# Start-up order of the two-layer kernel: weight and input loads, stack and value initialisation, first two batch preparations, per-expert weight streaming

A Trainium2 kernel in raw Bass, reviewed for correctness before it was run.

## The reference

~~~python
import numpy as np
import jax
import jax.numpy as jnp
def _softmax(x, axis=-1):
    return jax.nn.softmax(x, axis=axis)
def _gelu(x):
    return jax.nn.gelu(x, approximate=True)
def _silu(x):
    return jax.nn.silu(x)
def _sigmoid(x):
    return jax.nn.sigmoid(x)
def _layernorm(x, axis=-1, eps=1e-05):
    m = jnp.mean(x, axis=axis, keepdims=True)
    v = jnp.var(x, axis=axis, keepdims=True)
    return (x - m) / jnp.sqrt(v + eps)
def _scatter_add(tgt, idx, src, axis=0):
    return tgt.at[idx].add(src)
def _segment_sum(src, seg, n):
    return jax.ops.segment_sum(src, seg, n)
kernel_name = 'mk_seq_preln_d2_jaxref_r8_92dc67'
def setup_inputs(seed: int=0):
    np.random.seed(seed)
    _w = jnp.asarray
    def _L0_attn_setup():
        import jax, jax.numpy as jnp
        import numpy as np
        B, S, DIN, DIM = (1, 512, 128, 128)
        NH, NKV = (16, 4)
        HD = DIM // NH
        GS = NH // NKV
        key = jax.random.key(seed)
        ks = jax.random.split(key, 5)
        def w(k, shape, fan_in):
            return jax.random.normal(k, shape, jnp.float32) * fan_in ** (-0.5)
        return {'x': jax.random.normal(ks[0], (B, S, DIN), jnp.float32), 'wq': w(ks[1], (DIM, DIN), DIN), 'wk': w(ks[2], (NKV * HD, DIN), DIN), 'wv': w(ks[3], (NKV * HD, DIN), DIN), 'wo': w(ks[4], (DIM, DIM), DIM)}
    _L0_attn_in = _L0_attn_setup()
    def _L0_ffn_setup():
        import jax, jax.numpy as jnp
        import numpy as np
        B, S, DIM, FFN, E = (4, 256, 128, 512, 8)
        key = jax.random.key(seed)
        k0, k1, k2, k3 = jax.random.split(key, 4)
        scale = 0.02
        return {'hidden_states': jax.random.normal(k0, (B, S, DIM), jnp.float32), 'router_w': jax.random.normal(k1, (DIM, E), jnp.float32) * scale, 'router_b': jnp.zeros((E,), jnp.float32), 'w1': jax.random.normal(k2, (E, DIM, 2 * FFN), jnp.float32) * scale, 'w2': jax.random.normal(k3, (E, FFN, DIM), jnp.float32) * scale}
    _L0_ffn_in = _L0_ffn_setup()
    def _L1_attn_setup():
        import jax, jax.numpy as jnp
        import numpy as np
        D_MODEL = 128
        N_HEADS = 16
        HEAD_DIM = D_MODEL // N_HEADS
        KV_LATENT = 32
        LN_EPS = 1e-05
        def apply_rope(x):
            b, h, t, d = x.shape
            half = d // 2
            pos = jnp.arange(t, dtype=x.dtype)[:, None]
            inv_freq = 1.0 / 10000.0 ** (jnp.arange(half, dtype=x.dtype) / half)
            angles = pos * inv_freq[None, :]
            sin = jnp.sin(angles)[None, None]
            cos = jnp.cos(angles)[None, None]
            x1, x2 = (x[..., :half], x[..., half:])
            return jnp.concatenate([x1 * cos - x2 * sin, x1 * sin + x2 * cos], axis=-1)
        key = jax.random.key(seed)
        ks = jax.random.split(key, 6)
        d, L = (D_MODEL, KV_LATENT)
        s = 1.0 / np.sqrt(d)
        sl = 1.0 / np.sqrt(L)
        return {'x': jax.random.normal(ks[0], (2, 256, d), dtype=jnp.float32), 'W_q': jax.random.uniform(ks[1], (d, d), jnp.float32, -s, s), 'W_dkv': jax.random.uniform(ks[2], (d, L), jnp.float32, -s, s), 'W_uk': jax.random.uniform(ks[3], (L, d), jnp.float32, -sl, sl), 'W_uv': jax.random.uniform(ks[4], (L, d), jnp.float32, -sl, sl), 'W_o': jax.random.uniform(ks[5], (d, d), jnp.float32, -s, s), 'ln_gamma': jnp.ones((L,), jnp.float32), 'ln_beta': jnp.zeros((L,), jnp.float32)}
    _L1_attn_in = _L1_attn_setup()
    def _L1_ffn_setup():
        import jax, jax.numpy as jnp
        import numpy as np
        D, H, O, E, TOPK = (128, 512, 128, 8, 2)
        B, L = (2, 256)
        ROUTE_SCALE = 1.0
        key = jax.random.key(seed)
        ks = jax.random.split(key, 7)
        gb = float(np.sqrt(6.0 / (E + D)))
        return {'x': jax.random.normal(ks[0], (B, L, D), dtype=jnp.float32), 'gate_w': jax.random.uniform(ks[1], (E, D), jnp.float32, -gb, gb), 'gate_b': jnp.zeros((E,), jnp.float32), 'w1': jax.random.normal(ks[2], (E, D, H), jnp.float32) * 0.02, 'b1': jnp.zeros((E, H), jnp.float32), 'w2': jax.random.normal(ks[3], (E, H, O), jnp.float32) * 0.02, 'b2': jnp.zeros((E, O), jnp.float32)}
    _L1_ffn_in = _L1_ffn_setup()
    _d = {'L0_attn_x': _L0_attn_in['x'], 'L0_attn_wq': _L0_attn_in['wq'], 'L0_attn_wk': _L0_attn_in['wk'], 'L0_attn_wv': _L0_attn_in['wv'], 'L0_attn_wo': _L0_attn_in['wo'], 'L0_ffn_router_w': _L0_ffn_in['router_w'], 'L0_ffn_router_b': _L0_ffn_in['router_b'], 'L0_ffn_w1': _L0_ffn_in['w1'], 'L0_ffn_w2': _L0_ffn_in['w2'], 'L1_attn_W_q': _L1_attn_in['W_q'], 'L1_attn_W_dkv': _L1_attn_in['W_dkv'], 'L1_attn_W_uk': _L1_attn_in['W_uk'], 'L1_attn_W_uv': _L1_attn_in['W_uv'], 'L1_attn_W_o': _L1_attn_in['W_o'], 'L1_attn_ln_gamma': _L1_attn_in['ln_gamma'], 'L1_attn_ln_beta': _L1_attn_in['ln_beta'], 'L1_ffn_gate_w': _L1_ffn_in['gate_w'], 'L1_ffn_gate_b': _L1_ffn_in['gate_b'], 'L1_ffn_w1': _L1_ffn_in['w1'], 'L1_ffn_b1': _L1_ffn_in['b1'], 'L1_ffn_w2': _L1_ffn_in['w2'], 'L1_ffn_b2': _L1_ffn_in['b2']}
    _x0 = _d['L0_attn_x']
    _d['L0_attn_x'] = jax.random.normal(jax.random.fold_in(jax.random.key(seed), 1), (8, 512, 128), dtype=_x0.dtype)
    del _x0
    return _d
def reference(L0_attn_x, L0_attn_wq, L0_attn_wk, L0_attn_wv, L0_attn_wo, L0_ffn_router_w, L0_ffn_router_b, L0_ffn_w1, L0_ffn_w2, L1_attn_W_q, L1_attn_W_dkv, L1_attn_W_uk, L1_attn_W_uv, L1_attn_W_o, L1_attn_ln_gamma, L1_attn_ln_beta, L1_ffn_gate_w, L1_ffn_gate_b, L1_ffn_w1, L1_ffn_b1, L1_ffn_w2, L1_ffn_b2):
    def _L0_attn_ref(x, wq, wk, wv, wo):
        import jax, jax.numpy as jnp
        import numpy as np
        B, S, DIN, DIM = (1, 512, 128, 128)
        NH, NKV = (16, 4)
        HD = DIM // NH
        GS = NH // NKV
        b, s, _ = x.shape
        q = (x @ wq.T).reshape(b, s, NKV, GS, HD)
        k = (x @ wk.T).reshape(b, s, NKV, HD)
        v = (x @ wv.T).reshape(b, s, NKV, HD)
        scale = jnp.asarray(HD ** 0.5, x.dtype)
        att = jnp.einsum('bsgmd,btgd->bgmst', q, k) / scale
        causal = jnp.triu(jnp.ones((s, s), bool), 1)
        att = jnp.where(causal, -jnp.inf, att)
        att = jax.nn.softmax(att, axis=-1)
        ctx = jnp.einsum('bgmst,btgd->bsgmd', att, v).reshape(b, s, DIM)
        return ctx @ wo.T
    def _L0_ffn_ref(hidden_states, router_w, router_b, w1, w2):
        import jax, jax.numpy as jnp
        import numpy as np
        B, S, DIM, FFN, E = (4, 256, 128, 512, 8)
        b, s, d = hidden_states.shape
        x = hidden_states.reshape(-1, d)
        logits = x @ router_w + router_b
        route = jax.nn.softmax(logits, axis=1)
        max_prob = jnp.max(route, axis=1, keepdims=True)
        max_ind = jnp.argmax(route, axis=1)
        out = jnp.zeros_like(x)
        num_experts = w1.shape[0]
        for e in range(num_experts):
            h = x @ w1[e]
            a, g = jnp.split(h, 2, axis=1)
            y = jax.nn.silu(a) * g @ w2[e]
            out = jnp.where((max_ind == e)[:, None], y, out)
        out = out * max_prob
        return out.reshape(b, s, d)
    def _L1_attn_ref(x, W_q, W_dkv, W_uk, W_uv, W_o, ln_gamma, ln_beta):
        import jax, jax.numpy as jnp
        import numpy as np
        D_MODEL = 128
        N_HEADS = 16
        HEAD_DIM = D_MODEL // N_HEADS
        KV_LATENT = 32
        LN_EPS = 1e-05
        def apply_rope(x):
            b, h, t, d = x.shape
            half = d // 2
            pos = jnp.arange(t, dtype=x.dtype)[:, None]
            inv_freq = 1.0 / 10000.0 ** (jnp.arange(half, dtype=x.dtype) / half)
            angles = pos * inv_freq[None, :]
            sin = jnp.sin(angles)[None, None]
            cos = jnp.cos(angles)[None, None]
            x1, x2 = (x[..., :half], x[..., half:])
            return jnp.concatenate([x1 * cos - x2 * sin, x1 * sin + x2 * cos], axis=-1)
        b, t, _ = x.shape
        q = (x @ W_q).reshape(b, t, N_HEADS, HEAD_DIM).transpose(0, 2, 1, 3)
        lat = x @ W_dkv
        mu = jnp.mean(lat, axis=-1, keepdims=True)
        var = jnp.mean(jnp.square(lat - mu), axis=-1, keepdims=True)
        lat = (lat - mu) * jax.lax.rsqrt(var + LN_EPS) * ln_gamma + ln_beta
        k = (lat @ W_uk).reshape(b, t, N_HEADS, HEAD_DIM).transpose(0, 2, 1, 3)
        v = (lat @ W_uv).reshape(b, t, N_HEADS, HEAD_DIM).transpose(0, 2, 1, 3)
        q = apply_rope(q)
        k = apply_rope(k)
        scores = jnp.einsum('bhqd,bhkd->bhqk', q, k) / jnp.sqrt(jnp.float32(HEAD_DIM))
        causal = jnp.tril(jnp.ones((t, t), dtype=bool))
        scores = jnp.where(causal[None, None], scores, -jnp.inf)
        attn = jax.nn.softmax(scores, axis=-1)
        out = jnp.einsum('bhqk,bhkd->bhqd', attn, v)
        out = out.transpose(0, 2, 1, 3).reshape(b, t, D_MODEL)
        return out @ W_o
    def _L1_ffn_ref(x, gate_w, gate_b, w1, b1, w2, b2):
        import jax, jax.numpy as jnp
        import numpy as np
        D, H, O, E, TOPK = (128, 512, 128, 8, 2)
        B, L = (2, 256)
        ROUTE_SCALE = 1.0
        Bb, Ll, Dd = x.shape
        N = Bb * Ll
        x_flat = x.reshape(N, Dd)
        logits = x_flat @ gate_w.T + gate_b
        probs = jax.nn.softmax(logits * ROUTE_SCALE, axis=-1)
        topk_vals, topk_idx = jax.lax.top_k(probs, TOPK)
        dense_gate = jnp.zeros((N, E), probs.dtype).at[jnp.arange(N)[:, None], topk_idx].set(topk_vals)
        h = jax.nn.relu(jnp.einsum('nd,edh->neh', x_flat, w1) + b1)
        y = jnp.einsum('neh,eho->neo', h, w2) + b2
        out_flat = jnp.einsum('ne,neo->no', dense_gate, y)
        return out_flat.reshape(Bb, Ll, O)
    x = L0_attn_x
    x = x + _L0_attn_ref(_layernorm(x, axis=-1), L0_attn_wq, L0_attn_wk, L0_attn_wv, L0_attn_wo)
    x = x + _L0_ffn_ref(_layernorm(x, axis=-1), L0_ffn_router_w, L0_ffn_router_b, L0_ffn_w1, L0_ffn_w2)
    x = x + _L1_attn_ref(_layernorm(x, axis=-1), L1_attn_W_q, L1_attn_W_dkv, L1_attn_W_uk, L1_attn_W_uv, L1_attn_W_o, L1_attn_ln_gamma, L1_attn_ln_beta)
    x = x + _L1_ffn_ref(_layernorm(x, axis=-1), L1_ffn_gate_w, L1_ffn_gate_b, L1_ffn_w1, L1_ffn_b1, L1_ffn_w2, L1_ffn_b2)
    return x
_drawn_inputs = setup_inputs
def setup_inputs(seed=0):
    import zlib
    import numpy as np
    out = dict(_drawn_inputs(seed))
    spreads = {'L0_ffn_router_b': (0.0, 0.8),
     'L1_attn_ln_gamma': (1.0, 0.6),
     'L1_attn_ln_beta': (0.0, 0.747),
     'L1_ffn_gate_b': (0.0, 2.0),
     'L1_ffn_b1': (0.0, 2.0),
     'L1_ffn_b2': (0.0, 0.677)}
    factors = {'L0_ffn_router_w': 8.0,
     'L0_ffn_w1': 8.0,
     'L0_ffn_w2': 8.0,
     'L1_attn_W_q': 3.374,
     'L1_attn_W_uk': 3.405,
     'L1_ffn_gate_w': 2.688,
     'L1_ffn_w1': 7.191,
     'L1_ffn_w2': 2.84}
    for name, (base, spread) in spreads.items():
        noise = np.random.default_rng([zlib.crc32(name.encode()), seed]).standard_normal(out[name].shape)
        drawn = base * np.exp(spread * noise) if base else spread * noise
        out[name] = jnp.asarray(drawn.astype(out[name].dtype))
    for name, factor in factors.items():
        out[name] = (out[name] * factor).astype(out[name].dtype)
    return out
~~~

## The kernel before

This version passed the check below.

Parts that the change does not touch are left out, as marked.

~~~python
import concourse.bass as bass
from concourse import mybir
from contextlib import ExitStack
F32 = mybir.dt.float32
BF16 = mybir.dt.bfloat16
I32 = mybir.dt.int32
ALU = mybir.AluOpType
ACT = mybir.ActivationFunctionType
AX = mybir.AxisListType.X
P = 128
BATCHES, SEQ, DIM = 8, 512, 128
QT = SEQ // P
TILES = BATCHES * QT
HEADS, HD = 16, 8
KV0 = 4
LATENT = 32
EXPERTS = 8
FFN = 512
FCH = FFN // P
HALVES = 2
GB = BATCHES // HALVES
GT = GB * QT
TOPK = (1, 2)
SLOTS = tuple(GT * k + EXPERTS - 1 for k in TOPK)
MAXSLOTS = max(SLOTS)
EPS = 1e-5
SCALE = float(HD) ** -0.5
NEG = -3.0e38
VW = HD + 1
CW = 32
GROUPS = 6
RUNS_OF_Q = ((0, 3, 0, 0), (3, 2, 1, 0), (5, 1, 2, 0))
RUNS_OF_K = ((0, 3, 0, 1), (3, 2, 0, 1), (5, 1, 0, 0))
MAXROW = 96
UNITS = (((0, 0),), ((1, 0),), ((2, 0), (3, 256)))
C_ID, C_FIRST, C_ONE, C_RANK, C_THR, C_SLOT, C_HALF = 0, 128, 256, 264, 272, 288, 328
C_ALL = 332
# ... lines 38 to 40 left out
class Landed:
    def __init__(self, sem, value):
        self.sem, self.value = sem, value
class Queue:
    def __init__(self, sem):
        self.sem, self.steps, self.seen = sem, [], {}
    def wait(self, *points):
        for p in points:
# ... lines 49 to 52 left out
            if self.seen.get(key, -1) < at:
# ... lines 54 to 56 left out
                self.steps.append(p)
    def do(self, make):
        ticket = Ticket(self, len(self.steps))
        self.steps.append((ticket, make))
# ... lines 61 to 67 left out
    def emit(self, eng):
        for s in self.steps:
            if isinstance(s, Landed):
                eng.wait_ge(s.sem, s.value)
            elif isinstance(s, Ticket):
                eng.wait_ge(s.queue.sem, s.value)
            else:
                ins = s[1](eng)
                if s[0].used:
                    ins.then_inc(self.sem, 1)
class Stream:
    def __init__(self, sem):
        self.sem, self.sent = sem, 0
    def start(self, queue, make):
        queue.do(lambda e: make(e).then_inc(self.sem, 16))
        self.sent += 16
        return Landed(self.sem, self.sent)
# ... lines 85 to 89 left out
class Ring:
    def __init__(self, slots):
        self.slots, self.at = slots, -1
    def next(self):
# ... lines 94 to 97 left out
        return slot
def weave(main, steps, *sides):
    live = [[g, n, a, z, 0] for g, n, a, z in sides]
    def advance(s, upto):
# ... lines 102 to 116 left out
def two_layers(nc, d):
    ctx = ExitStack()
    with ctx:
        def sb(name, shape, dt=F32):
            return ctx.enter_context(nc.sbuf_tensor(name, shape, dt))
        def sem(name):
            return ctx.enter_context(nc.semaphore(name))
        pe, act, dve, pool, sp = (Queue(sem(n)) for n in ("pe_done", "act_done", "dve_done", "pool_done", "sp_done"))
        X = sb("X", [P, TILES, DIM])
# ... lines 126 to 150 left out
        VROW = HEADS * VW + CW - VW
# ... lines 152 to 164 left out
        gathered = Ring([Slot(sb(f"gathered{i}", [P, DIM])) for i in range(4)])
        gather_streams = [Stream(sem(f"gathered_sem{i}")) for i in range(4)]
        xn = Slot(sb("xn", [P, QT, DIM]))
        xn_t = Ring([Slot(sb(f"xn_t{i}", [P, SEQ])) for i in range(3)])
# ... lines 169 to 181 left out
        R = [sb(f"route{i}", [P, GT, EXPERTS]) for i in range(6)]
# ... lines 183 to 191 left out
        psum = ctx.enter_context(nc.psum_tensor("psum", [P, 8, SEQ], F32))
# ... lines 193 to 197 left out
        sorted_in = [nc.dram_tensor(f"sorted_in{g}", (MAXSLOTS * P, DIM), F32, kind="Internal").ap() for g in range(HALVES)]
        sorted_out = [nc.dram_tensor(f"sorted_out{g}", (MAXSLOTS * P, DIM), F32, kind="Internal").ap() for g in range(HALVES)]
        parts_out = {(n, i): nc.dram_tensor(f"{n}_parts{i}", (P, GROUPS, SEQ), BF16, kind="Internal").ap() for n in "qk" for i in range(2)}
        max_out = [nc.dram_tensor(f"max_parts_out{i}", (3, QT * HEADS, P), BF16, kind="Internal").ap() for i in range(2)]
        ident = consts[:, C_ID:C_ID + P]
        def mm(out, lhsT, rhs, start=True, stop=True):
            return pe.do(lambda e: e.matmul(out, lhsT, rhs, start=start, stop=stop))
        def transpose(out, in_, idn):
            return pe.do(lambda e: e.transpose(out, in_, idn))
        def func(out, in_, f, scale=1.0):
            return act.do(lambda e: e.activation(out, in_, f, scale=scale))
        def copy_a(out, in_):
            return func(out, in_, ACT.Copy)
        def copy_v(out, in_):
            return dve.do(lambda e: e.tensor_copy(out, in_))
        def tt(out, a, b, op, q=dve):
            return q.do(lambda e: e.tensor_tensor(out, a, b, op))
        def ts(out, a, s1, s2, op0, op1=ALU.bypass):
            return dve.do(lambda e: e.tensor_scalar(out, a, s1, s2, op0, op1))
        def stt(out, a, s, b, op0, op1):
            return dve.do(lambda e: e.scalar_tensor_tensor(out=out, in0=a, scalar=s, in1=b, op0=op0, op1=op1))
        def reduce(out, in_, op, negate=False):
            return dve.do(lambda e: e.tensor_reduce(out=out, in_=in_, axis=AX, op=op, negate=negate))
        def scan(out, keep, add):
            return dve.do(lambda e: e.tensor_tensor_scan(out, keep, add, 0.0, ALU.mult, ALU.add))
        def dma(stream, out, in_, q=sp):
            return stream.start(q, lambda e: e.dma_start(out, in_))
        load_x = [Stream(sem(f"load_x{b}")) for b in range(BATCHES)]
        x_ready = [None] * BATCHES
        x_view = d["x"].rearrange("b (t p) d -> b p t d", p=P)
        load_c = Stream(sem("load_consts"))
        load_a = Stream(sem("load_attention_weights"))
        load_w = Stream(sem("load_expert_weights"))
        def load_batch(b):
            x_ready[b] = dma(load_x[b], X[:, QT * b:QT * b + QT, :], x_view[b])
        load_batch(0)
        dma(load_c, consts[:, :], d["consts"])
        got_consts = dma(load_c, scratch[:, 0:2 * P], d["masks"])
        for out, in_ in ((wq0[:, :], d["wq0"]), (wkv0[:, 0, :], d["wk0"]), (wkv0[:, 1, :], d["wv0"]), (wo0[:, :], d["wo0"])):
            got_attention = dma(load_a, out, in_)
        load_batch(1)
        got_attention1 = None
        load_a1 = Stream(sem("load_attention1_weights"))
        for out, in_ in ((router[0][:, :], d["router0"]), (router[1][:, :], d["router1"]),
                         (router_b[:, 0, :], d["router_b0"].partition_broadcast(P)),
                         (router_b[:, 1, :], d["router_b1"].partition_broadcast(P)),
                         (wq1[:, :], d["wq1"]), (wq1_sw[:, :], d["wq1_sw"]), (wo1[:, :], d["wo1"]), (wdkv[:, :], d["wdkv"]),
                         (wu1[:, 0, :], d["wuk"]), (wu1[:, 1, :], d["wuk_sw"]), (wu1[:, 2, :], d["wuv"]),
                         (ln_gb[:, 0, :], d["ln_gamma"].partition_broadcast(P)),
                         (ln_gb[:, 1, :], d["ln_beta"].partition_broadcast(P)),
                         (b2_all[:, :, :], d["b2"].rearrange("e n -> (e n)").partition_broadcast(P).rearrange("p (e n) -> p e n", e=EXPERTS)),
                         (cos_t[:, :], d["cos"]), (sin_t[:, :], d["sin"])):
            got_attention1 = dma(load_a1, out, in_)
        for b in range(2, BATCHES):
            load_batch(b)
        def load_layer0_experts():
            for e in range(EXPERTS):
                dma(load_w, w1[0][:, e, :], d["w1_0"][e])
            return dma(load_w, w2[0].rearrange("p e (c n) -> p e c n", c=FCH), d["w2_0"].rearrange("e (c p) n -> p e c n", p=P))
        PAIR_OF_ONES = 1.0 + 0x3F80 / 2.0 ** 23
        stacks_set = [[], []]
        def set_stacks(i, q):
            q.do(lambda e: e.memset(q_stack[i][:, :, :].bitcast(F32), 0.0))
            z = q.do(lambda e: e.memset(k_stack[i][:, :, :].bitcast(F32), 0.0))
            q.wait(z)
            stacks_set[i] = [q.do(lambda e: e.memset(k_stack[i][MAXROW:P, :, :].bitcast(F32), PAIR_OF_ONES))]
        for i in range(3):
            values_set = pool.do(lambda e, i=i: e.memset(values[i][:, :, :], 1.0))
        pool.wait(values_set)
        set_stacks(0, pool)
        pool.wait(*stacks_set[0])
        zeroed = pool.do(lambda e: e.memset(xn_half[:, :, :], 0.0))
        dve.wait(got_consts)
        copy_v(ident_bf[:, :], ident)
        copy_v(mask_bf[:, :], scratch[:, 0:P])
        dve.do(lambda e: e.memset(ones_bf[:, :], 1.0))
        bf_ready = copy_v(tri_bf[:, :], scratch[:, P:2 * P])
        for slot in expd.slots:
            slot.freed = [bf_ready]
        for q in (pe, act, pool, sp):
            q.wait(got_consts)
        pe.wait(bf_ready)
        act.wait(values_set)
        def fill_with_zeros():
            zero_fill = Stream(sem("zero_fill"))
            sp.wait(zeroed)
            for g in range(HALVES):
                for s in range(0, MAXSLOTS, GT):
                    n = min(GT, MAXSLOTS - s)
                    filled = dma(zero_fill, sorted_in[g][s * P:(s + n) * P, :].rearrange("(t p) d -> p t d", p=P), xn_half[:, 0:n, :])
            for s in xn_half_slots:
                s.free(filled)
            return filled
        def row_stats(src):
            s = ln_small.next()
            st, mv, ve, rs = s.ap[:, :, 0:6], s.ap[:, :, 6:8], s.ap[:, :, 8:9], s.ap[:, :, 9:10]
            dve.wait(*s.freed)
            for t in range(QT):
                a = dve.do(lambda e, t=t, rows=src(t): e.bn_stats(st[:, t, :], rows))
            dve.wait(a)
            for t in range(QT):
                a = dve.do(lambda e, t=t: e.bn_aggr(mv[:, t, :], st[:, t, :]))
            dve.wait(a)
            a = ts(ve, mv[:, :, 1:2], EPS, None, ALU.add)
            pool.wait(a)
            a = tt(rs, ve, consts[:, C_HALF:C_HALF + QT].unsqueeze(2), ALU.pow, pool)
            yield
            dve.wait(a)
            return s, mv, rs
        def normalise(b, out):
            dve.wait(x_ready[b])
            s, mv, rs = yield from row_stats(lambda t: X[:, QT * b + t, :])
            for t in range(QT):
                a = ts(out[:, t, :], X[:, QT * b + t, :], mv[:, t, 0:1], rs[:, t, :], ALU.subtract, ALU.mult)
            s.free(a)
            return a
        def transposed_rows(src, ready):
            bk, dst = misc.next(), xn_t.next()
            pe.wait(ready, *bk.freed)
            for t in range(QT):
                a = transpose(bk.ap[:, t * P:(t + 1) * P], src[:, t, :], ident)
            act.wait(a, *dst.freed)
            c = copy_a(dst.ap, bk.ap)
            bk.free(c)
            return dst, c, a
        def split(src, dst, n, rest_slot, release):
# ... lines 324 to 327 left out
            yield
            act.wait(r)
            mid = copy_a(dst[:, 1, 0:n], rest_slot.ap[:, 0:n])
            yield
            pool.wait(mid)
            lo = tt(dst[:, 2, 0:n], rest_slot.ap[:, 0:n], dst[:, 1, 0:n], ALU.subtract, pool)
            rest_slot.freed = [lo]
            yield
            return lo
        stack_streams = {(n, i, f): Stream(sem(f"{n}_stacked{i}{f}")) for n in "qk" for i in range(2) for f in range(2)}
        stack_streams.update({("m", i): Stream(sem(f"m_stacked{i}")) for i in range(2)})
        stack_free = [[], []]
        values_free = [[], [], []]
        stacked = {}
        maxima_in = [None, None]
        values_in = [None, None, None]
        park_streams = {(n, i): Stream(sem(f"{n}_parked{i}")) for n in "qkm" for i in range(2)}
        def park(which, pr, ready, i, n=SEQ):
            out = parts_out[which, i]
            sp.wait(ready)
            for row, rows, part, step in (RUNS_OF_Q if which == "q" else RUNS_OF_K):
                def run_of(ap):
                    return ap[:, part:part + rows, :] if step else ap[:, part:part + 1, :].to_broadcast([ap.shape[0], rows, n])
                if n == SEQ:
                    parked[which, i] = dma(park_streams[which, i], out[:, row:row + rows, :], run_of(pr.ap))
                    continue
                for t in range(QT):
                    parked[which, i] = dma(park_streams[which, i], out[0:KV0 * HD, row:row + rows, t * P:(t + 1) * P],
                                           run_of(pr.ap[32 * t:32 * t + 32, :, 0:n]))
            pr.free(parked[which, i])
        parked = {}
        def load_stacks(layer, b):
            i = b % 2
            for f in range(2):
                for which, dst in (("k", k_stack[i]), ("q", q_stack[i])):
                    heads = (KV0 if layer == 0 and which == "k" else HEADS) // 2
                    sp.wait(parked[which, i], *stacks_set[i], *stack_free[i])
                    stacked[which, i, f] = dma(
                        stack_streams[which, i, f], dst[0:GROUPS * HD, f * heads:(f + 1) * heads, :],
# ... lines 367 to 369 left out
        def front0(b):
# ... lines 371 to 381 left out
            pr = parts.next()
            act.wait(a, *pr.freed)
            lo = yield from split(bk.ap, pr.ap, SEQ, rest, bk.free)
            park("q", pr, lo, i)
# ... lines 386 to 391 left out
            xt.free(a)
            act.wait(a, *values_free[b % 3])
            values_in[b % 3] = copy_a(values[b % 3][:, :, 0:KV0 * VW].rearrange("p t (g w) -> p t g w", w=VW)[:, :, :, 0:HD],
                                      bk.ap[:, P:2 * P].rearrange("p (t g d) -> p t g d", t=QT, g=KV0))
            pr = parts.next()
            act.wait(*pr.freed)
            lo = yield from split(bk.ap[:, 0:P], pr.ap, P, rest, bk.free)
            park("k", pr, lo, i, P)
            yield
        def rotate(bk0, bk1, ready):
# ... lines 402 to 405 left out
            bk1.free(b)
            pool.wait(a, b)
            c = tt(exact.ap, rot[0].ap, rot[1].ap, ALU.add, pool)
            rot[1].freed = [c]
# ... lines 410 to 412 left out
        def front1(b):
# ... lines 414 to 420 left out
            bk = misc.next()
            pe.wait(got_attention1, c, *bk.freed)
            for t in range(QT):
                a = mm(bk.ap[:, t * LATENT:(t + 1) * LATENT], xt.ap[:, t * P:(t + 1) * P], wdkv[:, :])
            act.wait(a, *lat_n.freed)
            lat = copy_a(lat_n.ap, bk.ap[:, 0:QT * LATENT].rearrange("p (t n) -> p t n", t=QT))
            bk.free(lat)
# ... lines 428 to 444 left out
            pr = parts.next()
            act.wait(c, *pr.freed)
            lo = yield from split(exact.ap, pr.ap, SEQ, rest, exact_free)
            park("q", pr, lo, i)
# ... lines 449 to 452 left out
            lat_n.freed = [a]
            act.wait(a, *lat_t.freed)
            c = copy_a(lat_t.ap, bk.ap[0:LATENT, :])
            bk.free(c)
# ... lines 457 to 468 left out
            lat_t.freed = [a]
            act.wait(a, *values_free[b % 3])
            values_in[b % 3] = copy_a(values[b % 3][:, :, 0:HEADS * VW].rearrange("p t (h w) -> p t h w", w=VW)[:, :, :, 0:HD],
                                      bk.ap.rearrange("p (t h d) -> p t h d", t=QT, h=HEADS))
            bk.free(values_in[b % 3])
            yield
            pr = parts.next()
            act.wait(c, *pr.freed)
            lo = yield from split(exact.ap, pr.ap, SEQ, rest, exact_free)
            park("k", pr, lo, i)
            yield
        def kv_of(layer, h):
            return h // (HEADS // KV0) if layer == 0 else h
        def maxima(layer, b):
            i = b % 2
            nm = neg_max[i]
# ... lines 485 to 507 left out
            nm.freed = [a]
            act.wait(a, *max_parts.freed)
            lo = yield from split(bk.ap[0:n, 0:P], max_parts.ap, P, max_rest, bk.free)
            sp.wait(lo)
            m_parked = dma(park_streams["m", i], max_out[i].rearrange("s p n -> p s n"), max_parts.ap)
            max_parts.freed = [m_parked]
            sp.wait(m_parked, *stack_free[i])
            for t in range(QT):
                maxima_in[i] = dma(stack_streams["m", i], q_stack[i][MAXROW:MAXROW + 3, :, t * P:(t + 1) * P],
                                   max_out[i][:, t * HEADS:(t + 1) * HEADS, :])
            yield
        def prep(layer, b):
            return (front0 if layer == 0 else front1)(b)
        PREP_STEPS = (12, 17)
        MAX_STEPS = 45
        LAG = 2
        waiting, quads_done, projections = [], [], []
        def value_products(layer, b, quad, u, p, masked):
# ... lines 526 to 534 left out
            if u == len(UNITS) - 1:
                act.wait(a, *ctx_raw.freed)
                cp = copy_a(ctx_raw.ap, value_bank.ap)
                value_bank.freed = [cp]
# ... lines 539 to 558 left out
        def projection(layer, b, ctx_done):
# ... lines 560 to 565 left out
            ctx_t = xn_t.next()
            act.wait(a, *ctx_t.freed)
            c = copy_a(ctx_t.ap, bk.ap)
            bk.free(c)
            yield
            bk = misc.next()
            pe.wait(c, got_attention if layer == 0 else got_attention1, *bk.freed)
            for t in range(QT):
                a = mm(bk.ap[:, t * P:(t + 1) * P], ctx_t.ap[:, t * P:(t + 1) * P], wo[:, :])
# ... lines 575 to 590 left out
        def core(layer, b):
            i = b % 2
            pe.wait(maxima_in[i])
            for quad in range(4):
                for u, blocks in enumerate(UNITS):
                    p = expd.next()
                    width = blocks[-1][1] + SEQ - blocks[-1][0] * P
                    for c in range(4):
# ... lines 599 to 601 left out
                        for j, off in blocks:
                            a = mm(bk.ap[:, off:off + SEQ - j * P], k_stack[i][:, kv_of(layer, h), j * P:(j + 1) * P],
                                   q_stack[i][:, h, j * P:SEQ])
                        act.wait(a, *p.freed)
                        x = func(p.ap[:, c, 0:width], bk.ap[:, 0:width], ACT.Exp, SCALE)
                        bk.free(x)
                        yield
                    pool.wait(x)
                    if len(blocks) == 1:
                        diag, pat = p.ap[:, :, 0:P], [[0, 4], [1, P]]
# ... lines 612 to 626 left out
        CORE_STEPS = 60
# ... lines 628 to 632 left out
        def route_rows(layer, b):
# ... lines 634 to 642 left out
            bk = misc.next()
            pe.wait(c, got_attention1, *bk.freed)
            for t in range(QT):
                a = mm(bk.ap[:, t * EXPERTS:(t + 1) * EXPERTS], xt.ap[:, t * P:(t + 1) * P], router[layer][:, :])
            xt.free(a)
            dve.wait(a, got_attention1, *logits.freed)
            r = tt(logits.ap[:, QT * g4:QT * g4 + QT, :], bk.ap[:, 0:QT * EXPERTS].rearrange("p (t e) -> p t e", t=QT),
                   router_b[:, layer:layer + 1, :].to_broadcast([P, QT, EXPERTS]), ALU.add)
# ... lines 651 to 660 left out
        def route(layer, g):
# ... lines 662 to 671 left out
            logits.freed = [a]
            act.wait(a)
            a = func(R[1][:, :, :], R[0][:, :, :], ACT.Exp)
            chain(a)
            chain(reduce(total, R[1][:, :, :], ALU.add))
            chain(dve.do(lambda e: e.reciprocal(total, total)))
            cur = R[1]
            for k in range(TOPK[layer]):
# ... lines 680 to 709 left out
                     consts[:, C_THR:C_THR + GT].unsqueeze(1).to_broadcast([P, EXPERTS, GT]), ALU.is_gt))
            chain(reduce(tiles, et(r2), ALU.add))
            chain(scan(cum, consts[:, C_ONE:C_ONE + EXPERTS], tiles))
            chain(tt(base, cum, tiles, ALU.subtract))
            chain(tt(r3, r0, bk.ap[:, n:2 * n], ALU.subtract))
            chain(tt(r5, r3, bk.ap[:, 0:n], ALU.add))
            a = chain(stt(et(r3), base.unsqueeze(2).to_broadcast([P, EXPERTS, GT]), float(P), et(r5), ALU.mult, ALU.add))
            bk.free(a)
            places = et(r3).rearrange("p e t -> p t e")
            for k in range(TOPK[layer]):
                chain(tt(R[2][:, :, :], onehot[k][:, :, :], places, ALU.mult))
                chain(reduce(vm, R[2][:, :, :], ALU.add))
                placed = chain(copy_v(rows_of[g][k][:, :], vm))
            ns = SLOTS[layer]
            sc = slot_cmp[:, 0:ns, :]
            chain(tt(sc, consts[0:1, C_SLOT:C_SLOT + ns].unsqueeze(2).to_broadcast([1, ns, EXPERTS]),
                     cum[0:1, :].unsqueeze(1).to_broadcast([1, ns, EXPERTS]), ALU.is_ge))
            chain(reduce(slot_f[:, 0:ns], sc, ALU.add))
            chain(ts(slot_f[:, 0:ns], slot_f[:, 0:ns], float(EXPERTS - 1), None, ALU.min))
            experts_ready[g] = chain(copy_v(expert_of[g][:, 0:ns], slot_f[:, 0:ns]))
            yield
            places_ready[g] = placed
        places_ready = [None, None]
        def scatter(layer, g, x):
            pool.wait(places_ready[g], filled, xn_ready[x], *tiles_read[g])
            for t in range(QT * x, QT * x + QT):
                for k in range(TOPK[layer]):
                    sent[g][x] = scatter_streams[x].start(pool, lambda e, t=t, k=k: e.indirect_dma_start(
                        sorted_in[g][:, :], bass.IndirectOffsetOnAxis(ap=rows_of[g][k][:, t:t + 1], axis=0),
                        xn_half[:, t, :], None))
                    yield
            xn_half_slots[x].free(sent[g][x])
        SCATTER_STEPS = tuple(QT * k for k in TOPK)
        def load_layer1_experts():
            sp.wait(*weights_free)
            for e in range(EXPERTS):
                dma(load_w, w1[1][:, e, :], d["w1_1"][e])
            dma(load_w, w2[1].rearrange("p e (c n) -> p e c n", c=FCH), d["w2_1"].rearrange("e (c p) n -> p e c n", p=P))
            return dma(load_w, b1_all, d["b1"].rearrange("e n -> (e n)").partition_broadcast(P).rearrange("p (e n) -> p e n", e=EXPERTS))
        weights_free = []
        in_streams = [Stream(sem(f"rows_in{i}")) for i in range(2)]
        out_streams = [Stream(sem(f"rows_out{i}")) for i in range(2)]
        stored = [[], []]
        gathers_done = [[], []]
        def experts(layer, g, got_w):
            ns = SLOTS[layer]
            hb = Ring(bank[0:4])
            tb = misc
            side = (bank[5], bank[6])
            pe.wait(got_w, experts_ready[g])
            dve.wait(got_w)
            tiles_read[g] = []
            group = {}
            def fetch(q):
                n = min(4, ns - 4 * q)
                src = rows_in.next()
                sp.wait(*sent[g], *src.freed)
                got = dma(in_streams[rows_in.at % 2], src.ap[:, 0:n * P].rearrange("p (t n) -> p t n", t=n),
                          sorted_in[g][4 * q * P:(4 * q + n) * P, :].rearrange("(t p) d -> p t d", p=P))
                tiles_read[g] = [got] + tiles_read[g][:1]
                return src, got, n
            def turn(q, src, got, n):
                bk, dst = side[q % 2], rows_t.next()
                pe.wait(got, *bk.freed)
                for t in range(n):
                    a = transpose(bk.ap[:, t * P:(t + 1) * P], src.ap[:, t * P:(t + 1) * P], ident)
                src.free(a)
                act.wait(a, *dst.freed)
                c = copy_a(dst.ap[:, 0:n * P], bk.ap[:, 0:n * P])
                bk.free(c)
                group[q] = [dst, c, rows_out.next(), n, rows_out.at % 2]
            def first(j):
# ... lines 782 to 791 left out
                for n, x in enumerate(h):
                    a = pe.do(lambda e, n=n, x=x: e.matmul(
                        x.ap, xs, w1[layer][:, bass.ds(reg["e"], 1), n * FFN:(n + 1) * FFN].rearrange("p a n -> p (a n)"),
                        start=True, stop=True))
                dst.free(a)
                hd = hidden.next()
                if layer == 0:
                    s = silu_a.next()
                    act.wait(a, *s.freed)
                    f = func(s.ap, h[0].ap, ACT.Silu)
                    dve.wait(f, *hd.freed)
# ... lines 803 to 812 left out
                dve.wait(a, *hd.freed)
                m = dve.do(lambda e: e.tensor_tensor(hd.ap, h[0].ap, b1_all[:, bass.ds(dreg["e"], 1), :].rearrange("p a n -> p (a n)"), ALU.add))
                h[0].free(m)
                return reg, hd, m, dreg
            def turn_hidden(j, hd, m):
                bk, ht = tb.next(), hidden_t.next()
                pe.wait(m, *bk.freed)
                for c in range(FCH):
                    a = transpose(bk.ap[:, c * P:(c + 1) * P], hd.ap[:, c * P:(c + 1) * P], ident)
                hd.free(a)
                act.wait(a, *ht.freed)
                c = func(ht.ap, bk.ap, ACT.Copy if layer == 0 else ACT.Relu)
                bk.free(c)
                return ht, c
            def second(j, ht, c, reg, dreg):
# ... lines 828 to 834 left out
                for k in range(FCH):
                    a = pe.do(lambda e, k=k: e.matmul(
                        bk.ap[:, cols], ht.ap[:, k * P:(k + 1) * P],
                        w2[layer][:, bass.ds(reg["e"], 1), k * DIM:(k + 1) * DIM].rearrange("p a n -> p (a n)"),
                        start=(k == 0), stop=(k == FCH - 1)))
                ht.free(a)
                weights_free[:] = [a]
                group[q][5:] = group[q][5:] + [dreg]
                if j % 4 == n - 1:
# ... lines 844 to 846 left out
                    else:
                        for x, rg in enumerate(group[q][5:]):
                            done = dve.do(lambda e, x=x, rg=rg: e.tensor_tensor(
                                out.ap[:, x * P:(x + 1) * P], bk.ap[:, x * P:(x + 1) * P],
                                b2_all[:, bass.ds(rg["e"], 1), :].rearrange("p a n -> p (a n)"), ALU.add))
                if j % 4 == n - 1:
                    bk.free(done)
                    sp.wait(done, *gathers_done[g])
                    got = dma(out_streams[slot], sorted_out[g][4 * q * P:(4 * q + n) * P, :].rearrange("(t p) d -> p t d", p=P),
                              out.ap[:, 0:n * P].rearrange("p (t n) -> p t n", t=n))
                    out.free(got)
                    stored[g] = [got] + stored[g][:1]
            stored[g] = []
            quads = (ns + 3) // 4
# ... lines 861 to 863 left out
            for j in range(ns + 2):
                if j % 4 == 0 and j // 4 + 1 < quads:
                    fetched[j // 4 + 1] = fetch(j // 4 + 1)
                if j < ns:
# ... lines 868 to 870 left out
                if j >= 2:
                    fj = f[j - 2]
                    second(j - 2, *t[j - 2], fj[0], fj[3] if layer else None)
                if j % 4 == 2 and j // 4 + 1 < quads:
                    turn(j // 4 + 1, *fetched[j // 4 + 1])
                yield
        def combine(layer, g, x):
            pool.wait(*stored[g])
            b = g * GB + x
            for t in range(QT * x, QT * x + QT):
                for k in range(TOPK[layer]):
                    s = gathered.next()
                    pool.wait(*s.freed)
                    got = gather_streams[gathered.at % 4].start(pool, lambda e, t=t, k=k, s=s: e.indirect_dma_start(
                        s.ap[:, :], None, sorted_out[g][0:SLOTS[layer] * P, :], bass.IndirectOffsetOnAxis(ap=rows_of[g][k][:, t:t + 1], axis=0)))
                    dve.wait(got, gates_ready[g], x_ready[b])
                    row = X[:, g * GT + t, :]
                    a = stt(row, s.ap[:, :], gates[g][k][:, t:t + 1], row, ALU.mult, ALU.add)
                    s.free(a)
                    x_ready[b] = a
                    yield
            if layer == 1:
                sp.wait(x_ready[b])
                dma(out_stream, d["out"].rearrange("b (t p) d -> b p t d", p=P)[b], X[:, QT * b:QT * b + QT, :])
            gathers_done[g] = [x_ready[b]]
            route_free[g] = [x_ready[b], *weights_free]
        out_stream = Stream(sem("out_stored"))
        def run(gen):
            for _ in gen:
                pass
        def chain_of(*gens):
            for g in gens:
                yield from g
        def stacks(layer, b):
            load_stacks(layer, b)
            yield
        def prologue(layer):
            return chain_of(prep(layer, 0), stacks(layer, 0), prep(layer, 1), stacks(layer, 1), maxima(layer, 0))
        PROLOGUE_STEPS = tuple(2 * n + 2 + MAX_STEPS for n in PREP_STEPS)
        run(prep(0, 0))
        set_stacks(1, dve)
        pe.wait(*stacks_set[0], *stacks_set[1])
        run(chain_of(stacks(0, 0), prep(0, 1), stacks(0, 1)))
        filled = fill_with_zeros()
        got_w = load_layer0_experts()
        run(maxima(0, 0))
        for layer in range(2):
            for b in range(BATCHES):
                sides = []
                if b > 0:
                    sides.append((after(layer, b - 1), 8, 0.5, 0.95))
                if b + 1 < BATCHES:
                    sides.append((maxima(layer, b + 1), MAX_STEPS, 0.08, 0.75))
                if b + 2 < BATCHES:
                    sides.append((prep(layer, b + 2), PREP_STEPS[layer], 0.0, 0.8))
                if b > GB:
                    done = (b - GB - 1,) if b < BATCHES - 1 else (GB - 2, GB - 1)
                    sides.append((chain_of(*[scatter(layer, 0, x) for x in done]), len(done) * SCATTER_STEPS[layer], 0.0, 0.45 * len(done)))
                if layer == 1 and b < GB:
                    sides.append((combine(0, 1, b), QT, 0.0, 0.6))
                if layer == 1 and b == 1:
                    got_w = load_layer1_experts()
                weave(core(layer, b), CORE_STEPS, *sides)
            shared = []
            for s in expd.slots:
                shared += s.freed
            rings = (rows_in, rows_t, silu_a, hidden, hidden_t, rows_out)
            for r in rings:
                for s in r.slots:
                    s.freed = list(shared)
            weave(experts(layer, 0, got_w), SLOTS[layer] + 2,
                  (chain_of(after(layer, BATCHES - 1), *[scatter(layer, 1, x) for x in range(GB)]),
                   6 + GB * SCATTER_STEPS[layer], 0.0, 0.9))
            sides = [(chain_of(*[combine(layer, 0, x) for x in range(GB)]), GB * SCATTER_STEPS[layer], 0.0, 0.3 + 0.6 * layer)]
            if layer == 0:
                sides.append((prologue(1), PROLOGUE_STEPS[1], 0.3, 1.0))
            weave(experts(layer, 1, got_w), SLOTS[layer] + 2, *sides)
            if layer == 0:
                shared = []
                for r in rings:
                    for s in r.slots:
                        shared += s.freed
                for s in expd.slots:
                    s.freed = list(shared)
        run(chain_of(*[combine(1, 1, x) for x in range(GB)]))
        sp.wait(Landed(out_stream.sem, out_stream.sent))
        for s in out_streams + scatter_streams:
            sp.wait(Landed(s.sem, s.sent))
        for q in (pe, act, dve, pool, sp):
            q.count()
        block = ctx.enter_context(nc.Block())
        @block.sync
        def _(eng):
            sp.emit(eng)
        @block.scalar
        def _(eng):
            act.emit(eng)
        @block.vector
        def _(eng):
            dve.emit(eng)
        @block.gpsimd
        def _(eng):
            pool.emit(eng)
        @block.tensor
        def _(eng):
            pe.emit(eng)
def constants():
# ... lines 978 to 981 left out
    masks = np.zeros((P, 2 * P), np.float32)
    masks[:, 0:P] = np.where(p[None, :] > p[:, None], NEG, 0.0)
    masks[:, P:2 * P] = p[:, None] < p[None, :]
    c[:, C_FIRST:C_FIRST + P] = p[None, :] % GT != 0
    c[:, C_ONE:C_ONE + EXPERTS] = 1.0
    c[:, C_RANK:C_RANK + EXPERTS] = EXPERTS - np.arange(EXPERTS)
# ... lines 988 to 990 left out
    half = HD // 2
    pos = np.arange(SEQ, dtype=np.float32)[:, None]
    inv = (1.0 / 10000.0 ** (np.arange(half, dtype=np.float32) / half)).astype(np.float32)
    ang = (pos * inv[None, :]).astype(np.float32)
    sin, cos = np.sin(ang).T, np.cos(ang).T
    cos_t = np.tile(np.concatenate([cos, cos], 0), (HEADS, 1))
    sin_t = np.tile(np.concatenate([-sin, sin], 0), (HEADS, 1))
    return c, masks, np.ascontiguousarray(cos_t, np.float32), np.ascontiguousarray(sin_t, np.float32)
def kernel(**inputs):
    import numpy as np
# ... lines 1001 to 1017 left out
    d = {k: nc.dram_tensor(f"in_{k}", v.shape, mybir.dt.from_np(v.dtype), kind="ExternalInput").ap() for k, v in arrays.items()}
    d["out"] = nc.dram_tensor("out_0", (BATCHES, SEQ, DIM), F32, kind="ExternalOutput").ap()
# ... lines 1020 to 1023 left out
~~~

## The change

The change shortens the time before the first attention core and spreads the expert-weight traffic over the cores. Loads not needed at once move into `load_rest`, issued after batch 0's stacks, and `got_attention1` becomes a fixed target. The large memsets all run on GpSimd behind batch 0's first statistics, and the preparation of batch 1 is woven into `maxima(0, 0)`. Each expert's `w1`, `w2` and, in layer 1, `b1` is loaded just before one of the eight cores instead of in one burst.

~~~diff
--- before.py
+++ after.py
@@ -235,39 +235,38 @@
         got_consts = dma(load_c, scratch[:, 0:2 * P], d["masks"])
         for out, in_ in ((wq0[:, :], d["wq0"]), (wkv0[:, 0, :], d["wk0"]), (wkv0[:, 1, :], d["wv0"]), (wo0[:, :], d["wo0"])):
             got_attention = dma(load_a, out, in_)
         load_batch(1)
-        got_attention1 = None
         load_a1 = Stream(sem("load_attention1_weights"))
-        for out, in_ in ((router[0][:, :], d["router0"]), (router[1][:, :], d["router1"]),
-                         (router_b[:, 0, :], d["router_b0"].partition_broadcast(P)),
-                         (router_b[:, 1, :], d["router_b1"].partition_broadcast(P)),
-                         (wq1[:, :], d["wq1"]), (wq1_sw[:, :], d["wq1_sw"]), (wo1[:, :], d["wo1"]), (wdkv[:, :], d["wdkv"]),
-                         (wu1[:, 0, :], d["wuk"]), (wu1[:, 1, :], d["wuk_sw"]), (wu1[:, 2, :], d["wuv"]),
-                         (ln_gb[:, 0, :], d["ln_gamma"].partition_broadcast(P)),
-                         (ln_gb[:, 1, :], d["ln_beta"].partition_broadcast(P)),
-                         (b2_all[:, :, :], d["b2"].rearrange("e n -> (e n)").partition_broadcast(P).rearrange("p (e n) -> p e n", e=EXPERTS)),
-                         (cos_t[:, :], d["cos"]), (sin_t[:, :], d["sin"])):
-            got_attention1 = dma(load_a1, out, in_)
-        for b in range(2, BATCHES):
-            load_batch(b)
-        def load_layer0_experts():
-            for e in range(EXPERTS):
-                dma(load_w, w1[0][:, e, :], d["w1_0"][e])
-            return dma(load_w, w2[0].rearrange("p e (c n) -> p e c n", c=FCH), d["w2_0"].rearrange("e (c p) n -> p e c n", p=P))
+        got_attention1 = Landed(load_a1.sem, 16 * 16)
+        def load_rest():
+            for b in range(2, BATCHES):
+                load_batch(b)
+            for out, in_ in ((router[0][:, :], d["router0"]), (router[1][:, :], d["router1"]),
+                             (router_b[:, 0, :], d["router_b0"].partition_broadcast(P)),
+                             (router_b[:, 1, :], d["router_b1"].partition_broadcast(P)),
+                             (wq1[:, :], d["wq1"]), (wq1_sw[:, :], d["wq1_sw"]), (wo1[:, :], d["wo1"]), (wdkv[:, :], d["wdkv"]),
+                             (wu1[:, 0, :], d["wuk"]), (wu1[:, 1, :], d["wuk_sw"]), (wu1[:, 2, :], d["wuv"]),
+                             (ln_gb[:, 0, :], d["ln_gamma"].partition_broadcast(P)),
+                             (ln_gb[:, 1, :], d["ln_beta"].partition_broadcast(P)),
+                             (b2_all[:, :, :], d["b2"].rearrange("e n -> (e n)").partition_broadcast(P).rearrange("p (e n) -> p e n", e=EXPERTS)),
+                             (cos_t[:, :], d["cos"]), (sin_t[:, :], d["sin"])):
+                got = dma(load_a1, out, in_)
+            assert got.value == got_attention1.value
+        def load_layer0_expert(e):
+            dma(load_w, w1[0][:, e, :], d["w1_0"][e])
+            return dma(load_w, w2[0][:, e, :].rearrange("p (c n) -> p c n", c=FCH), d["w2_0"][e].rearrange("(c p) n -> p c n", p=P))
         PAIR_OF_ONES = 1.0 + 0x3F80 / 2.0 ** 23
         stacks_set = [[], []]
         def set_stacks(i, q):
             q.do(lambda e: e.memset(q_stack[i][:, :, :].bitcast(F32), 0.0))
             z = q.do(lambda e: e.memset(k_stack[i][:, :, :].bitcast(F32), 0.0))
             q.wait(z)
             stacks_set[i] = [q.do(lambda e: e.memset(k_stack[i][MAXROW:P, :, :].bitcast(F32), PAIR_OF_ONES))]
-        for i in range(3):
-            values_set = pool.do(lambda e, i=i: e.memset(values[i][:, :, :], 1.0))
-        pool.wait(values_set)
-        set_stacks(0, pool)
-        pool.wait(*stacks_set[0])
-        zeroed = pool.do(lambda e: e.memset(xn_half[:, :, :], 0.0))
+        def set_values():
+            for i in range(3):
+                a = pool.do(lambda e, i=i: e.memset(values[i][:, :, :], 1.0))
+            act.wait(a)
         dve.wait(got_consts)
         copy_v(ident_bf[:, :], ident)
         copy_v(mask_bf[:, :], scratch[:, 0:P])
         dve.do(lambda e: e.memset(ones_bf[:, :], 1.0))
@@ -276,12 +275,11 @@
             slot.freed = [bf_ready]
         for q in (pe, act, pool, sp):
             q.wait(got_consts)
         pe.wait(bf_ready)
-        act.wait(values_set)
         def fill_with_zeros():
             zero_fill = Stream(sem("zero_fill"))
-            sp.wait(zeroed)
+            sp.wait(pool.do(lambda e: e.memset(xn_half[:, :, :], 0.0)))
             for g in range(HALVES):
                 for s in range(0, MAXSLOTS, GT):
                     n = min(GT, MAXSLOTS - s)
                     filled = dma(zero_fill, sorted_in[g][s * P:(s + n) * P, :].rearrange("(t p) d -> p t d", p=P), xn_half[:, 0:n, :])
@@ -739,14 +737,13 @@
                         xn_half[:, t, :], None))
                     yield
             xn_half_slots[x].free(sent[g][x])
         SCATTER_STEPS = tuple(QT * k for k in TOPK)
-        def load_layer1_experts():
+        def load_layer1_expert(e):
             sp.wait(*weights_free)
-            for e in range(EXPERTS):
-                dma(load_w, w1[1][:, e, :], d["w1_1"][e])
-            dma(load_w, w2[1].rearrange("p e (c n) -> p e c n", c=FCH), d["w2_1"].rearrange("e (c p) n -> p e c n", p=P))
-            return dma(load_w, b1_all, d["b1"].rearrange("e n -> (e n)").partition_broadcast(P).rearrange("p (e n) -> p e n", e=EXPERTS))
+            dma(load_w, w1[1][:, e, :], d["w1_1"][e])
+            dma(load_w, w2[1][:, e, :].rearrange("p (c n) -> p c n", c=FCH), d["w2_1"][e].rearrange("(c p) n -> p c n", p=P))
+            return dma(load_w, b1_all[:, e, :], d["b1"][e].partition_broadcast(P))
         weights_free = []
         in_streams = [Stream(sem(f"rows_in{i}")) for i in range(2)]
         out_streams = [Stream(sem(f"rows_out{i}")) for i in range(2)]
         stored = [[], []]
@@ -906,15 +903,22 @@
             yield
         def prologue(layer):
             return chain_of(prep(layer, 0), stacks(layer, 0), prep(layer, 1), stacks(layer, 1), maxima(layer, 0))
         PROLOGUE_STEPS = tuple(2 * n + 2 + MAX_STEPS for n in PREP_STEPS)
-        run(prep(0, 0))
-        set_stacks(1, dve)
-        pe.wait(*stacks_set[0], *stacks_set[1])
-        run(chain_of(stacks(0, 0), prep(0, 1), stacks(0, 1)))
+        first_prep, second_prep = prep(0, 0), prep(0, 1)
+        next(first_prep)
+        next(first_prep)
+        set_values()
+        set_stacks(0, pool)
+        next(second_prep)
+        run(chain_of(first_prep, stacks(0, 0)))
+        load_rest()
+        set_stacks(1, pool)
+        pe.wait(*stacks_set[0])
+        weave(maxima(0, 0), MAX_STEPS, (second_prep, PREP_STEPS[0], 0.0, 0.8))
+        load_stacks(0, 1)
+        pe.wait(*stacks_set[1])
         filled = fill_with_zeros()
-        got_w = load_layer0_experts()
-        run(maxima(0, 0))
         for layer in range(2):
             for b in range(BATCHES):
                 sides = []
                 if b > 0:
@@ -927,10 +931,9 @@
                     done = (b - GB - 1,) if b < BATCHES - 1 else (GB - 2, GB - 1)
                     sides.append((chain_of(*[scatter(layer, 0, x) for x in done]), len(done) * SCATTER_STEPS[layer], 0.0, 0.45 * len(done)))
                 if layer == 1 and b < GB:
                     sides.append((combine(0, 1, b), QT, 0.0, 0.6))
-                if layer == 1 and b == 1:
-                    got_w = load_layer1_experts()
+                got_w = (load_layer0_expert, load_layer1_expert)[layer](b)
                 weave(core(layer, b), CORE_STEPS, *sides)
             shared = []
             for s in expd.slots:
                 shared += s.freed
~~~

## The check

The check is the build for the chip, then a run in the instruction-level simulator with its race detector on. The run must end, and the outputs must be finite and agree with the reference within bounds. The ways it can end:

A. it passes
B. a data race: two accesses to the same memory (SBUF, PSUM or DRAM) that nothing orders, a PSUM bank conflict among them
C. a semaphore race: a wait that different increments can meet, or an increment or clear that is not ordered with a wait and can change what the wait sees
D. deadlock or hang: instructions wait on each other for ever, whether the build finds the cycle, the simulator stops, or the run times out
E. NaN or inf turns up in an output or on the way
F. wrong values: finite, but they differ from the reference by more than the check allows
G. a read of memory that was never written or still holds another tile's data, or an access out of bounds
H. the build refuses the kernel: no space, an operand or instruction that the hardware rules do not allow, or a check of the builder such as low-precision accumulation
I. the chip stops the program with an error

## The review, before the run

**Forward semaphore target.** `got_attention1 = Landed(load_a1.sem, 16 * 16)` now exists before its DMAs.
- The list in `load_rest` holds 2 routers, 2 router biases, 4 of wq1/wq1_sw/wo1/wdkv, 3 of wu1, 2 of ln_gb, b2, cos and sin. That is 16 transfers, 256 in all, and the `assert` checks it.
- The visible waits on it sit in `front1`, `projection` and `route_rows`, all recorded after `load_rest()`.
- Of the preparation steps, only those of `front0` are recorded before it, and those need `got_attention`. Every other wait names an earlier-recorded step, so the recording order is a valid schedule and no cycle appears.

**`load_w` counts.** Layer 0 sends 8 × 2 × 16 = 256, layer 1 adds 8 × 3 × 16 = 384, reaching 640.
- `got_w` is overwritten per batch, and `experts` sees only the value after b = 7, which is the full total. No partial count is waited on.
- Layer 1 increments follow `sp.wait(*weights_free)`, which is behind both layer 0 waiters: PE directly, DVE through the hidden activations.
- BATCHES equals EXPERTS, so `(b)` covers every expert.

**Weight reuse.** At layer 1, b = 0, `weights_free` already holds the last `second` matmul of `experts(0, 1)`. PE order puts all `first` reads before it. Issuing at b = 0 instead of b = 1 removes no visible ordering.

**Values.** `set_values` records three memsets and `act.wait(a)` after two steps of `first_prep`. The ACT copy into `values[0]` comes after the three-yield q `split`, so it is behind the wait. PE sees the ones columns through `values_in`.

**Stacks.** `load_stacks` waits on `stacks_set[i]`, and both calls come after the matching `set_stacks`. PE waits for set 0 before `maxima(0, 0)` and for set 1 before the layer loop. The `maxima_in` DMA follows SP's wait for set 0. Moving set 1 to Pool reuses the Pool sequence that set 0 already ran.

**Dropped Pool self-waits.** The values, stacks and `xn_half` memsets touch different buffers. The one overlapping pair, inside `k_stack`, keeps `q.wait(z)`.

**Zero fill.** `sp.wait(pool.do(...))` orders memset before DMA. `xn_half_slots` are freed with `filled` before `after(0, 0)` can write. `filled` is the last of its stream, so it means all six transfers.

**Two preparations at once (least trusted).** `next(second_prep)` runs while `first_prep` is unfinished, and `xn` is a single slot.
- The first step stops at the yield in `row_stats`, so it only reads X and takes an `ln_small` slot. The earlier slot was released by the second `next(first_prep)`.
- `front0`'s opening lines are hidden, so its wait on `xn.freed` might be recorded too early.
- Even then, batch 1's write to `xn` follows batch 0's `split` on DVE. That op waits on an ACT copy of a matmul, which PE issued after the transposes reading `xn`. The order holds.

**Weave of `maxima(0, 0)` and `second_prep`.** The layer loop already interleaves `maxima(b+1)` with `prep(b+2)`, and the two use `max_rest` and `rest` separately. The visible code frees PSUM banks before yielding. About three maxima steps fall between prep steps, against more than four in the layer-0 loop.

**Shapes.** `w2[0][:, e, :]` splits into (c n) against `(c p) n -> p c n`, which is the old layout for one expert. `d["b1"][e].partition_broadcast(P)` is [P, 512], like the router biases. `load_rest` sets `x_ready[2..7]` before `prep(0, 2)`.

**Numerics.** No arithmetic changed. `PAIR_OF_ONES` and the masks are as before.

What is left is the hidden text: a leftover use of a removed name, or a hidden bank held across a yield.

A 88%, B 4%, C 2%, D 2%, E 0.5%, F 1%, G 1%, H 1%, I 0.5%.
Forecast: A.

## The result

The version failed with a data race.

~~~text
RaceCondition: Serialization hazard (Pool instruction with Q7 core 0 writing SBUF partitions 96-111 then Pool instruction with Q7 core 6 writing SBUF partitions 96-111): the earlier instruction is Pool instruction #12 and engine Pool is only synchronized with Pool instructions through #11 when the current instruction issues; two Q7 cores both reading, or both writing, the same 16 SBUF partitions at the same time can corrupt data and hang the Pool engine (seen on trn2 hardware). Make the Pool engine wait for the earlier instruction's completion before it issues the current one.
Earlier instruction:
I-8802 :  PL Memset wait:S[pool_done]>=3 out=[dt.float32@k_stack0_set+393216:[[4096, 32], [1, 4096]]] mode=Const constant=1065369472  update:S[pool_done]++1
Current instruction:
I-8804 :  PL TensorTensor wait:S[dve_done]>=8 out=[dt.float32@ln_small1_set+9:[[40, 128], [10, 4]]] in=[dt.float32@ln_small1_set+8:[[40, 128], [10, 4]], dt.float32@consts_set+328:[[332, 128], [1, 4]]] op=AluOpType.pow 
~~~

## The repair

A later version passed the same check. Against the failing version:

~~~diff
--- before.py
+++ after.py
@@ -256,18 +256,19 @@
             dma(load_w, w1[0][:, e, :], d["w1_0"][e])
             return dma(load_w, w2[0][:, e, :].rearrange("p (c n) -> p c n", c=FCH), d["w2_0"][e].rearrange("(c p) n -> p c n", p=P))
         PAIR_OF_ONES = 1.0 + 0x3F80 / 2.0 ** 23
         stacks_set = [[], []]
         def set_stacks(i, q):
             q.do(lambda e: e.memset(q_stack[i][:, :, :].bitcast(F32), 0.0))
             z = q.do(lambda e: e.memset(k_stack[i][:, :, :].bitcast(F32), 0.0))
             q.wait(z)
             stacks_set[i] = [q.do(lambda e: e.memset(k_stack[i][MAXROW:P, :, :].bitcast(F32), PAIR_OF_ONES))]
+            q.wait(*stacks_set[i])
         def set_values():
             for i in range(3):
                 a = pool.do(lambda e, i=i: e.memset(values[i][:, :, :], 1.0))
             act.wait(a)
         dve.wait(got_consts)
         copy_v(ident_bf[:, :], ident)
         copy_v(mask_bf[:, :], scratch[:, 0:P])
         dve.do(lambda e: e.memset(ones_bf[:, :], 1.0))
         bf_ready = copy_v(tri_bf[:, :], scratch[:, P:2 * P])
~~~

## Why

**The fault.** Two Pool instructions that share no byte ran back to back with no wait between them that covers the first, and different Q7 cores served the same partitions in them.

The first is the last memset of `set_stacks(0, pool)`: `k_stack[i][MAXROW:P, :, :]` with `PAIR_OF_ONES`. The message identifies it:
- The offset 393216 divided by the row of 4096 is 96, which is `MAXROW`. The count is 32 partitions, so it covers 96-127.
- The constant 1065369472 is 0x3F803F80, the bits of `PAIR_OF_ONES`.

The second is the `ALU.pow` of `row_stats`, recorded by `next(second_prep)`. It writes `ln_small1` on all 128 partitions, from `consts` at column 328, which is `C_HALF`.

The tool says that core 0 writes 96-111 in the memset and that core 6 writes 96-111 in the pow. In this message the cores are therefore counted from the instruction's start partition: a memset that starts at 96 gives its first 16 partitions to core 0. An instruction that starts at 0 gives those partitions to core 6.

**The order recorded on Pool.** After the two `next(first_prep)` calls come three `values` memsets, the full `q_stack` memset, the full `k_stack` memset `z`, `q.wait(z)`, the memset from 96, a wait on DVE, and the pow.

The printed wait `S[pool_done]>=3` fits a count of the signalling instructions: the first preparation's pow, the last `values` memset, and `z`. The memset from 96 is the next one to signal, and nothing made Pool wait for it. The pow waits only for `S[dve_done]>=8`, which comes from batch 1's statistics and says nothing of that memset. Hence Pool is synchronised "through #11" and not #12.

**What the change did.** The earlier version had `pool.wait(*stacks_set[0])` straight after `set_stacks(0, pool)`, before the next Pool instruction. The change deleted it and moved `next(second_prep)`, with its pow, into that place. It also moved `set_stacks(1, …)` from DVE to Pool, again with no wait after it.

**The repair.** The single added line is `q.wait(*stacks_set[i])` at the end of `set_stacks`. It puts a wait on Pool's own completion semaphore right behind the memset from 96. No later Pool instruction, the pow included, can start on any core until that memset is done.

This is what the message asks for, so it cures the cause rather than hiding it. The diff has no other changed line. Being inside the function, it covers both calls.

The other deleted self-wait, `pool.wait(values_set)`, was not restored, and the repaired version passed. It was not needed for this check. That fits instructions that start at partition 0, where each core keeps the same partitions.

**Not settled.** The tool reported this one hazard. Whether the Pool instruction after `set_stacks(1, pool)` would have been refused too was not run.

## On a chip

It could do harm on a chip: the tool message says that two cores writing the same 16 partitions at once "can corrupt data and hang the Pool engine (seen on trn2 hardware)". The Trainium skill's GPSIMD Engine Reference supports the mechanism, saying that consecutive Pool instructions are no barrier between the cores, though the case it measured is a stale read. This kernel itself was not run on a chip.

## The review in hindsight

The forecast was A, with B at 4%. The step that went wrong was: "Dropped Pool self-waits. The values, stacks and `xn_half` memsets touch different buffers. The one overlapping pair, inside `k_stack`, keeps `q.wait(z)`."

It found the right lines and closed them by looking for shared bytes alone. It also compared only the memsets with each other, although the change had put the pow of `next(second_prep)` directly behind the stack memsets.

A second step was incomplete: "Moving set 1 to Pool reuses the Pool sequence that set 0 already ran." The memsets and `q.wait(z)` are indeed the same, but in the version that passed they were followed by `pool.wait(*stacks_set[0])`, and the diff deletes that line.

Two things in the code called for more suspicion. The deleted wait stood before a memset of `xn_half`, a different buffer, so no data dependence explained it. And `k_stack[i][MAXROW:P, :, :]` with `MAXROW = 96` is a Pool write that does not start at partition 0.

The exact rule, that cores count from the start partition, comes from the tool message; the GPSIMD page gives a fixed core-to-partition split. The page's warning that Pool instructions in sequence do not order the cores was still enough to doubt a removed Pool self-wait.

## What to carry to other kernels

When a change removes a wait of GpSimd on its own semaphore, disjoint buffers do not close the question. Compare the start partitions of the Pool instructions before it with those of the Pool instructions recorded after it, up to the next wait that covers the earlier ones: where they differ, different Q7 cores can serve the same 16 partitions, and where they do, the tool can demand a completion wait between them. A Pool instruction that starts at a partition other than 0 is best both preceded and followed by such a wait in the same helper, as the repaired `set_stacks` does, so that reordering its callers cannot lose it.
